# A change to a kernel

A Trainium2 kernel in raw Bass. Each change is traced through the code before it is run; then its result is given, and at the end why.

## The inputs

From the reference program:

~~~python
kernel_name = 'mk_macaron_d1_jaxref_r8_69a1c3'
~~~

The reference program's inputs, by name, type and shape:

~~~text
L0_attn_x: float32 [4, 1024, 128]
L0_attn_Wq: float32 [128, 128]
L0_attn_bq: float32 [128]
L0_attn_Wk: float32 [128, 128]
L0_attn_bk: float32 [128]
L0_attn_Wv: float32 [128, 128]
L0_attn_bv: float32 [128]
L0_attn_Wq2: float32 [128, 128]
L0_attn_bq2: float32 [128]
L0_attn_Wk2: float32 [128, 128]
L0_attn_bk2: float32 [128]
L0_attn_Wv2: float32 [128, 128]
L0_attn_bv2: float32 [128]
L0_attn_Wo: float32 [128, 128]
L0_attn_bo: float32 [128]
L0_attn_gamma: float32 [128]
L0_attn_beta: float32 [128]
L0_ffn_gate_w: float32 [8, 128]
L0_ffn_w1: float32 [8, 128, 512]
L0_ffn_b1: float32 [8, 512]
L0_ffn_w2: float32 [8, 512, 128]
L0_ffn_b2: float32 [8, 128]
~~~

## The kernel

This version passes the check below. Parts that the changes do not touch are left out, as marked.

~~~python
from contextlib import ExitStack
import concourse.bass as bass
from concourse import mybir
P = 128
B, L, D = 4, 1024, 128
E, F, TOPK = 8, 512, 2
H, DH = 16, 8
J = L // P
NC = TOPK * J
PB = 2
NQ = 2 * B // PB
NCP = PB * NC
PAIRS = PB * L * TOPK
FC = F // P
NT = (PAIRS - E) // P + E
# ... lines 16 to 19 left out
PARTS = [(0, 10), (10, 22), (22, 34), (34, NT)]
CUTS = [lo - 3 for lo, _ in PARTS[1:]]
SEL = 256.0
XS = 16.0
EPS_FFN, EPS_ATTN_OUT, EPS_QK = 1e-5, 1e-3, 1e-6
# ... lines 25 to 27 left out
F32, F16, I32 = mybir.dt.float32, mybir.dt.float16, mybir.dt.int32
# ... lines 29 to 31 left out
def macaron(nc, A_x, Wq, bq, Wk, bk, Wv, bv, Wq2, bq2, Wk2, bk2, Wv2, bv2, Wo, bo, gamma, beta,
            gate_w, w1, b1, w2, b2, out):
    with ExitStack() as ctx:
        def sb(name, shape, dt=F32):
            return ctx.enter_context(nc.sbuf_tensor(name, shape, dt))
        def ps(name, shape, dt=F32):
            return ctx.enter_context(nc.psum_tensor(name, shape, dt))
        def sem(name):
            return ctx.enter_context(nc.semaphore(name))
# ... lines 41 to 49 left out
        s_brow_in = sem("brow_in")
        s_blank = sem("blank")
        s_consts = sem("consts")
# ... lines 53 to 77 left out
        s_attn_stats = sem("attn_stats")
# ... lines 79 to 83 left out
        s_logits = sem("logits")
# ... lines 85 to 104 left out
        s_added = sem("added")
        s_half_added = sem("half_added")
        s_ids = sem("ids")
        s_comb = sem("comb")
        s_xa = sem("xa")
# ... lines 110 to 123 left out
        s_oT_ps = sem("oT_ps")
        s_oT_sb = sem("oT_sb")
        s_res_ps = sem("res_ps")
# ... lines 127 to 132 stand in the diff
        x_in = [sem(f"x_in{b}") for b in range(B)]
        blanked = [sem(f"blanked{q}") for q in range(NQ)]
        scattered = [[sem(f"scattered{q}{k}") for k in range(PB)] for q in range(NQ)]
        gathered = [sem(f"gathered{i}") for i in range(2)]
        slots_in = [sem(f"slots_in{k}") for k in range(len(PARTS))]
        y_out = [sem(f"y_out{k}") for k in range(len(PARTS))]
        xs_dram = [nc.dram_tensor(f"xs_dram{q}", [SLOTS, ROW], F16).ap() for q in range(NQ)]
        y_dram = [nc.dram_tensor(f"y_dram{q}", [PAIRS + SLOTS, D], F32).ap() for q in range(NQ)]
        x = sb("x", [P, B * J, D])
        x_flat = x[:].rearrange("p j d -> p (j d)")
        w1_bytes = sb("w1_bytes", [P, E * 2 * F * HALF], U8)
        w2_bytes = sb("w2_bytes", [P, E * 2 * F * HALF], U8)
        w1s, w2s = w1_bytes[:].bitcast(F16), w2_bytes[:].bitcast(F16)
        wraw = sb("wraw", [P, E * F])
        wraw2 = sb("wraw2", [P, E * F])
        b1raw = sb("b1raw", [40, F])
        b1s = sb("b1s", [P, F], F16)
        b1h = sb("b1h", [40, F], F16)
# ... lines 151 to 164 left out
        brow = sb("brow", [P, 5, D])
# ... lines 166 to 169 left out
        ones3 = sb("ones3", [P, P], BF16)
# ... lines 171 to 179 left out
        tnum = sb("tnum", [P, NTP])
        keep = sb("keep", [P, E * NCP])
        minus1 = sb("minus1", [P, 1])
# ... lines 183 to 189 stand in the diff
        zl = sb("zl", [P, 3, B * J, E])
        small = sb("small", [P, 8, B * J])
        masks = sb("masks", [P, E, NCP])
# ... lines 193 to 198 left out
        eidw = sb("eidw", [1, NT])
        eids = sb("eids", [1, NQ * NT], I32)
        posf = sb("posf", [P, 3, NCP], I32)
        posr = sb("posr", [P, NCP])
        rows = sb("rows", [P, NQ, NCP], I32)
        g12 = sb("g12", [P, 2 * B, NC])
        xsort = sb("xsort", [P, NT, ROW], F16)
        xT = sb("xT", [P, 2, 2 * P], F16)
        hh = sb("hh", [P, 2, F], F16)
        hl = sb("hl", [P, 2, F], F16)
        yall = sb("yall", [P, NT, D])
        yg = [wraw2[:, 0:NC * D].rearrange("p (c d) -> p c d", c=NC), sb("yg1", [P, NC, D])[:]]
# ... lines 211 to 229 left out
        numbers = xs[:].bitcast(I32)[:, :, D:D + 1]
        slot_numbers = xsort[:].bitcast(I32)[:, :, D:D + 1]
        later_rows = xs[:].bitcast(F32)[:, 2 * J:, 0:D].rearrange("p (i j) d -> p i j d", i=2)
        AT = [Attention((grid(wraw2[:, NC * D:]), grid(wraw[:, 2 * L:])), wraw[:, 0:2 * L], [LB[i][:] for i in range(4)], 0),
# ... lines 234 to 251 stand in the diff
        def beyond(t):
            return isinstance(t, int) and t >= NT
        block = ctx.enter_context(nc.Block())
        @block.sync
        def _(sp):
            def load_x(b):
                sp.dma_start(xb(b), A_x[b].rearrange("(p j) h -> p j h", j=J)).then_inc(x_in[b], 16)
            for b in range(B):
                load_x(b)
            sp.dma_start(gate_sb[:], gate_w).then_inc(s_gate_in, 16)
            sp.wait_ge(s_blank, 2)
            def blank(q):
                sp.dma_start(xs_dram[q].rearrange("(p t) c -> p t c", t=NT), xsort[:]).then_inc(blanked[q], 16)
            blank(0)
            sp.dma_start(wraw[:].rearrange("p (e f) -> p e f", e=E), w1.rearrange("e p f -> p e f")).then_inc(s_w1_in, 16)
            sp.dma_start(wraw2[:].rearrange("p (e c d) -> p e c d", e=E, c=FC),
                         w2.rearrange("e (c p) d -> p e c d", p=P)).then_inc(s_w2_in, 16)
            for r in (0, 32):
                sp.dma_start(b1raw[r:r + E, :], b1).then_inc(s_b1_in, 16)
                sp.dma_start(b2raw[r:r + E, :], b2).then_inc(s_b2_in, 16)
            for i, w in enumerate((Wq, Wk, Wv)):
                sp.dma_start(wq_sb[:, i, :], w).then_inc(s_wqkv_in, 16)
            for i, w in enumerate((Wq2, Wk2, Wv2)):
                sp.dma_start(wq2_sb[:, i, :], w).then_inc(s_wqkv2_in, 16)
            for i, v in enumerate((bq, bk, bv, bv2)):
                sp.dma_start(bcol[:, i:i + 1], v.rearrange("(p a) -> p a", a=1)).then_inc(s_bcol_in, 16)
            for i, v in enumerate((bq2, bk2, bo, gamma, beta)):
                sp.dma_start(brow[:, i, :], v.rearrange("(a d) -> a d", a=1).broadcast_to([P, D])).then_inc(s_brow_in, 16)
            sp.dma_start(wo_sb[:], Wo).then_inc(s_wo_in, 16)
            for q in range(1, NQ):
                blank(q)
            def load_slots(q):
                for landed in scattered[q]:
                    sp.wait_ge(landed, 16 * NC)
                if q == 0:
                    for k in range(NQ):
                        sp.wait_ge(blanked[k], 16)
                src = xs_dram[q].rearrange("(p t) c -> p t c", t=NT)
                for k, (lo, hi) in enumerate(PARTS):
                    if q:
                        sp.wait_ge(s_xT_ps, NT * (q - 1) + hi)
                        sp.wait_ge(y_out[k], 16 * (hi - lo) * q)
                    sp.dma_start(xsort[:, lo:hi, :], src[:, lo:hi, :]).then_inc(slots_in[k], 16)
            def load_y(i):
                q, k = i // PB, i % PB
# ... lines 297 to 325 stand in the diff
        def _(pool):
            g = nc.gpsimd
            n = 0
            def order(ins):
                nonlocal n
                n += 1
                ins.then_inc(s_consts, 1)
                pool.wait_ge(s_consts, n)
            g.memset(xsort[:].bitcast(I32), 0).then_inc(s_blank, 1)
            pool.wait_ge(s_blank, 1)
            g.iota(slot_numbers, [[1, NT]], base=PAIRS, channel_multiplier=NT).then_inc(s_blank, 1)
            g.memset(xs[:].bitcast(I32)[:, :, D + 1:], 0).then_inc(s_ids, 1)
# ... lines 338 to 357 left out
            def scatter_rows(q, k, choice):
                b = batches(q)[k]
                for j in range(J):
                    c = (k * TOPK + choice) * J + j
                    g.indirect_dma_start(
                        out=xs_dram[q], out_offset=bass.IndirectOffsetOnAxis(ap=rows[:, q, c:c + 1], axis=0),
                        in_=xs[:, b * J + j, :], in_offset=None).then_inc(scattered[q][k], 16)
            def scatter(q):
                pool.wait_ge(s_pos, q + 1)
                pool.wait_ge(s_xs_rows, PB * (q + 1))
                pool.wait_ge(blanked[q], 16)
                for k in range(PB):
                    if q >= 2:
                        pool.wait_ge(scattered[q - 2][k], 16 * NC)
                    number(q, k, 0)
                    scatter_rows(q, k, 0)
                for k in range(PB):
                    pool.wait_ge(scattered[q][k], 16 * J)
                    number(q, k, 1)
                    scatter_rows(q, k, 1)
            def scatter_results(q):
                for (lo, hi), done in zip(PARTS, y_out):
                    for t in range(lo, hi):
                        pool.wait_ge(s_y_sb, q * NT + t + 1)
# ... lines 382 to 392 stand in the diff
            word = pe.alloc_register("experts_of_tiles")
            def setup():
                pe.wait_ge(s_consts, 10)
# ... lines 396 to 407 left out
            def fold_biases():
                pe.wait_ge(s_bcol_in, 16 * 4)
                for i in range(2):
                    mm(LB[3][:, i * D:(i + 1) * D], bcol[:, i:i + 1].broadcast_to([P, P]), wq2_sb[:, i, :], start=True, stop=True)
                mm(LB[3][:, 2 * D:2 * D + 1], wq2_sb[:, 2, :], bcol[:, 2:3], start=True, stop=True).then_inc(s_bf_ps, 1)
            def largest():
# ... lines 414 to 417 left out
                mm(LB[2][:, 0:4], amax_row[:].broadcast_to([4, P]), ident[0:4, 0:4], start=True, stop=True).then_inc(s_largest_all, 1)
            def weights_ready():
                fold()
# ... lines 421 to 427 stand in the diff
                    pe.wait_ge(s_gate_sb, 1)
                for p, b in enumerate(batches(q)):
                    pe.wait_ge(s_xn[p], q + 1)
                    for j in range(J):
                        last = tr(AT[p].bank[j // 4][:, (j % 4) * P:(j % 4 + 1) * P], xn[:, p, j, :], ident[:])
                    last.then_inc(s_xnT_ps, 1)
                for p, b in enumerate(batches(q)):
                    pe.wait_ge(s_xnT_sb[p], q + 1)
                    for j in range(J):
# ... lines 437 to 442 stand in the diff
                last.then_inc(s_prefix, 1)
            def ffn(i):
                g0 = i * NT
                slots = xsort[:].rearrange("p t c -> p (t c)")
                def fetch(t):
                    pe.reg_load(word, eids[0:1, bass.ds(t + g0, 1)])
# ... lines 449 to 451 left out
                def slot_rows(t):
                    return [slots[:, bass.ds(t * ROW + k * D, D)] for k in range(2)]
                def weights(table, e):
                    pick = sel_bytes[:, bass.ds(e * (P * HALF), P * HALF)].bitcast(F16)
                    return pick, [[table[:, bass.ds(e * (2 * F * HALF) + (part * F + c * P) * HALF, P * HALF)].bitcast(F16)
# ... lines 457 to 460 left out
                def turn(t, src):
                    for k in range(2):
                        last = tr(xTp[:, k * P:(k + 1) * P], src[k], ident16[:])
                    last.then_inc(s_xT_ps, 1)
                def up(t, p, pick, w, src):
                    pe.wait_ge(s_xT_sb, t + (g0 + 1))
                    hi, lo = xT[:, p, 0:P], xT[:, p, P:2 * P]
# ... lines 468 to 489 left out
                def one_step(t, p, e_now, e_next):
# ... lines 491 to 494 left out
                    src = slot_rows(t + 2) if not beyond(t + 2) else []
# ... lines 496 to 502 left out
                def step(t, p):
                    e = experts()
                    fetch(t + 1)
                    one_step(t, p, e[0], e[1])
                def two_steps(t):
                    e = experts()
                    one_step(t, 1, e[0], e[1])
                    if not beyond(t + 2):
                        fetch(t + 2)
                    one_step(t + 1, 0, e[1], e[2])
                def part_landed(k):
                    pe.wait_ge(slots_in[k], 16 * (i + 1))
                def first():
                    pe.wait_ge(s_eids, i + 1)
                    if i == 0:
                        pe.wait_ge(s_w1_hi, 1)
                        pe.wait_ge(s_w1_lo, 1)
                        pe.wait_ge(s_b1_lo, 1)
                        pe.wait_ge(s_sel16, 1)
                    part_landed(0)
                    turn(0, slot_rows(0))
                    fetch(0)
                    up(0, 0, *weights(w1_bytes, experts()[0]), slot_rows(1))
                    if i == 0:
# ... lines 527 to 533 stand in the diff
                    return t.bank[j // 4][:, (j % 4) * P:(j % 4 + 1) * P]
                def row(r):
                    return r.unsqueeze(1).broadcast_to([P, 4, D])
                def columns(b, t):
                    pe.wait_ge(s_xa, b + 1)
# ... lines 539 to 541 left out
                def keys_and_queries(b, t):
                    pe.wait_ge(s_xaT_sb, b + 1)
                    for i, bank, done in ((1, 2, s_k_ps), (0, 0, s_q_ps)):
                        for k in range(2):
                            mm(t.bank[bank + k], ones3[:], row(rows3[:, i, :]), start=True, stop=False)
                        for j in range(J):
                            last = mm(tile(t, 4 * bank + j), t.xaT[:, j * P:(j + 1) * P], wf[:, i, :], start=False, stop=(j % 4 == 3))
                        last.then_inc(done, 1)
# ... lines 550 to 558 left out
                def heads(b, t):
                    pe.wait_ge(s_s_sb, b + 1)
                    pe.wait_ge(s_v_sb, b + 1)
                    for j in range(J):
                        last = mm(tile(t, j), t.vT[:, j * P:(j + 1) * P], t.sbd, start=True, stop=True)
                    last.then_inc(s_o_ps, 1)
                def residual(b, t):
                    for k in range(2):
                        mm(t.bank[2 + k], ones3[:], row(rows3[:, 2, :]), start=True, stop=False)
# ... lines 568 to 580 left out
                first, second = [(b, AT[b % 2]) for b in bs]
                for b in (first, second):
                    columns(*b)
                    keys_and_queries(*b)
                for b in (first, second):
                    states_and_values(*b)
                heads(*first)
                heads(*second)
                for b in (first, second):
                    residual(*b)
                    head_columns(*b)
                output(*first)
# ... lines 593 to 600 stand in the diff
                    ffn(job[1])
                elif job[0] == "M":
                    attend(batches(job[1]))
        @block.scalar
        def _(act):
# ... lines 606 to 624 left out
            def normalise(dst, src, lo, last_sem, m=J):
                for j in range(m):
                    last = a(dst[:, j, :], src[:, j, :], ACT.Identity, scale=lnw[:, 5, lo + j:lo + j + 1],
                             bias=lnw[:, 6, lo + j:lo + j + 1])
                if last_sem is not None:
                    last.then_inc(last_sem, 1)
            def evacuate(dst, banks, sem):
# ... lines 632 to 638 stand in the diff
                    act.wait_ge(s_xnT_ps, PB * q - 1)
                    act.wait_ge(s_xs_rows, PB * q - 1)
                normalise(xn[:, 0], xb(b), b * J, s_xn[0])
                high_rows(q, b)
                act.wait_ge(s_xnT_ps, PB * q + 1)
                if q:
# ... lines 645 to 650 stand in the diff
                act.wait_ge(s_z2, q + 1)
                a(small[:, 3, lo:hi], small[:, 2, lo:hi], ACT.Exp).then_inc(s_e2, 1)
            def high_rows(q, b):
                act.wait_ge(s_xn[b % 2], q + 1)
                if q >= 2:
                    act.wait_ge(scattered[q - 2][b % 2], 16 * NC)
                a(xs[:, b * J:(b + 1) * J, 0:D], xn[:, b % 2], ACT.Copy, scale=XS).then_inc(s_xhi, 1)
            def ffn(i):
                g0 = i * NT
                results = yall[:].rearrange("p t c -> p (t c)")
                def high(t, p):
                    act.wait_ge(s_h_ps, t + (g0 + 1))
                    a(hh[:, p, :], hp[p][:], ACT.Relu).then_inc(s_h_hi, 1)
                def part_free(k):
                    if i:
                        act.wait_ge(y_out[k], 16 * (PARTS[k][1] - PARTS[k][0]) * i)
                def result(t):
                    act.wait_ge(s_y_ps, t + (g0 + 1))
                    if isinstance(t, int) and t == 0:
                        part_free(0)
                    a(results[:, bass.ds(t * D, D)], yp[:, 0:D], ACT.Copy, scale=scl[:, 3:4]).then_inc(s_y_sb, 1)
                def step(t, p):
                    if not beyond(t + 1):
                        high(t + 1, 1 - p)
                    result(t)
# ... lines 676 to 685 stand in the diff
                    if b % 2:
                        for (lo, hi), done in zip(PARTS, y_out):
                            act.wait_ge(done, 16 * (hi - lo) * PB)
                    evacuate(t.xaT, t.bank, s_xaT_sb)
                def exponentials(b, t, ready, bank, done):
# ... lines 691 to 693 left out
                    last.then_inc(done, 1)
# ... lines 695 to 704 left out
                def head_columns(b, t):
                    act.wait_ge(s_oT_ps, b + 1)
# ... lines 707 to 713 stand in the diff
                inputs(*first)
                columns(*first)
                of_keys(*first)
                inputs(*second)
                of_queries(*first)
                columns(*second)
                of_keys(*second)
                of_queries(*second)
                for step in (values, head_columns, outputs):
                    step(*first)
# ... lines 724 to 731 stand in the diff
                elif job[0] == "C":
                    ffn(job[1])
                elif job[0] == "M":
                    act.wait_ge(s_bf_sb, 1)
                    attend(batches(job[1]))
        @block.vector
        def _(dve):
            v = nc.vector
            n = 0
            def link(ins):
                nonlocal n
                n += 1
                ins.then_inc(s_dve_order, 1)
                dve.wait_ge(s_dve_order, n)
            def setup():
                v.memset(minus1[:], -1.0)
# ... lines 748 to 755 stand in the diff
                                pick16[:, 32:32 + E].unsqueeze(2).broadcast_to([P, E, P]), ALU.add).then_inc(s_sel16, 1)
            def power(src, dst, by):
                link(v.tensor_scalar(scl[:, src:src + 1], scl[:, src:src + 1], 1e-15, 1e15, ALU.max, ALU.min))
                bits = scl[:].bitcast(U32)
                link(v.tensor_scalar(bits[:, src:src + 1], bits[:, src:src + 1], 0x7F800000, 0x7F800000,
                                     ALU.bitwise_and, ALU.bitwise_xor))
                link(v.tensor_scalar(scl[:, dst:dst + 1], scl[:, src:src + 1], by, None, ALU.mult))
            def split_weights():
# ... lines 764 to 772 left out
                link(v.scalar_tensor_tensor(scl[:, 4:5], scl[:, 8:9], float(D), scl[:, 9:10], ALU.mult, ALU.max))
                power(4, 0, 2.0 ** 8)
                link(v.tensor_scalar(scl[:, 2:3], scl[:, 0:1], XS, None, ALU.mult))
                v.tensor_scalar(scl[:, 6:7], scl[:, 2:3], 1.0 / SEL, None, ALU.mult)
                link(v.scalar_tensor_tensor(scl[:, 5:6], scl[:, 2:3], 2.0 ** -10, scl[:, 11:12], ALU.mult, ALU.mult))
                link(v.tensor_tensor(scl[:, 5:6], scl[:, 5:6], scl[:, 10:11], ALU.max))
                power(5, 1, 2.0 ** 12)
                link(v.tensor_tensor(scl[:, 7:8], scl[:, 1:2], scl[:, 2:3], ALU.mult))
                v.reciprocal(scl[:, 3:4], scl[:, 7:8])
                v.tensor_scalar(scl[:, 12:13], scl[:, 7:8], 1.0 / SEL, None, ALU.mult).then_inc(s_scales, 1)
                def low(dst, raw, scale, high, done):
                    v.scalar_tensor_tensor(dst, raw, scale, high, ALU.mult, ALU.subtract).then_inc(done, 1)
# ... lines 785 to 789 left out
                low(b1s[32:40, :], b1raw[32:40, :], scl[32:40, 6:7], b1h[32:40, :], s_b1_lo)
                dve.wait_ge(s_b2_hi, 1)
# ... lines 792 to 800 stand in the diff
                v.tensor_tensor(W[1], qe, qo, ALU.add)
                v.tensor_tensor(W[2], me, mo, ALU.add)
                link(v.tensor_tensor(W[0], me, mo, ALU.subtract))
# ... lines 804 to 823 stand in the diff
                if q < 2:
                    for k in (b, odd):
                        dve.wait_ge(x_in[k], 16)
                statistics(lambda j: x[:, lo + j, :], lo, m, EPS_FFN, s_route_stats)
# ... lines 828 to 830 left out
                for j in range(J):
                    c = odd * J + j
                    last = v.tensor_scalar(xn[:, 1, j, :], x[:, c, :], lnw[:, 5, c:c + 1], lnw[:, 6, c:c + 1], ALU.mult, ALU.add)
                last.then_inc(s_xn[1], 1)
                dve.wait_ge(s_xnT_ps, i + 1)
                if q:
                    dve.wait_ge(s_logits, i - 1)
                for k in range(2):
                    last = v.tensor_copy(xnT[1][:, k * 512:(k + 1) * 512], AT[1].bank[k])
# ... lines 840 to 845 stand in the diff
                    return a.unsqueeze(2).broadcast_to([P, m, E])
                def mask(k):
                    return masks[:].rearrange("p e (b k j) -> p k b j e", b=PB, k=TOPK)[:, k]
                def by_batch(a):
# ... lines 850 to 856 stand in the diff
                dve.wait_ge(s_zs, q + 1)
                def first_of(eqm, k):
                    link(v.tensor_tensor(eqm, eqm, rev[:].unsqueeze(1).broadcast_to([P, m, E]), ALU.mult))
# ... lines 860 to 875 stand in the diff
                gates = g12[:, PB * q:PB * (q + 1), :]
# ... lines 877 to 900 stand in the diff
                v.tensor_scalar(pf[1], pf[0], 7, None, ALU.logical_shift_right)
                link(v.tensor_scalar(pf[2], pf[0], P - 1, None, ALU.bitwise_and))
                v.scalar_tensor_tensor(rows[:, q, :], pf[2], float(NT), pf[1], ALU.mult, ALU.add).then_inc(s_pos, 1)
            def ffn(i):
                g0 = i * NT
# ... lines 906 to 911 left out
                def first():
                    columns(0, 0)
                    columns(1, 1)
                    low(0, 0)
                def step(t, p):
                    if not beyond(t + 2):
                        columns(t + 2, p)
                    if not beyond(t + 1):
                        low(t + 1, 1 - p)
                def two_steps(t):
                    step(t, 1)
                    step(t + 1, 0)
                def add(j, k):
# ... lines 925 to 958 stand in the diff
                last.then_inc(s_comb, 1)
                dve.wait_ge(s_comb, count)
# ... lines 961 to 969 stand in the diff
                        for k in range(2):
                            last = v.scalar_tensor_tensor(t.qk[:, i, 4 * k:4 * k + 4, :], t.exps[:, 4 * k:4 * k + 4, :], 1.0,
                                                          t.tiles(bank + k), ALU.min, ALU.max)
                        last.then_inc(done, 1)
                def dots(b, t):
                    dve.wait_ge(s_fq, b + 1)
                    dve.wait_ge(s_fk, b + 1)
                    link(v.tensor_tensor(t.tmp[:, 1], t.qk[:, 0], t.qk[:, 1], ALU.mult))
                    link(v.tensor_reduce(t.qks, t.tmp[:, 1].rearrange("p j (h e) -> p j h e", e=DH), AX, ALU.add))
                    link(v.tensor_scalar(t.qks, t.qks, EPS_QK, None, ALU.add))
                    link(v.reciprocal(t.rq, t.qks))
# ... lines 981 to 989 stand in the diff
                        last = v.tensor_tensor(t.tmp[:, 1, 4 * k:4 * k + 4, :].rearrange("p j (h e) -> p (j h) e", e=DH),
                                               t.bank[k].rearrange("p (g e) -> p g e", e=DH),
                                               t.rq[:, 4 * k:4 * k + 4, :].rearrange("p j h -> p (j h)").unsqueeze(2)
                                               .broadcast_to([P, 4 * H, DH]), ALU.mult)
                    last.then_inc(s_o_sb, 1)
                def outputs(b, t):
                    dve.wait_ge(s_wo_ps, b + 1)
                    statistics(lambda j: t.tiles(2 + j // 4)[:, j % 4, :], b * J, J, EPS_ATTN_OUT, s_attn_stats)
# ... lines 998 to 1017 stand in the diff
                dve.wait_ge(s_brow_in, 16 * 5)
                dve.wait_ge(s_bf_ps, 1)
                v.tensor_tensor(bvcol[:], LB[3][:, 2 * D:2 * D + 1], bcol[:, 3:4], ALU.add)
                link(v.scalar_tensor_tensor(rowrest[:, 0:2, :], LB[3][:, 0:2 * D].rearrange("p (i d) -> p i d", i=2), 1.0,
                                            brow[:, 0:2, :], ALU.add, ALU.add))
                link(v.tensor_copy(rowrest[:, 2, :], brow[:, 2, :]))
                for r in (0, 32, 64):
                    link(v.tensor_copy(rowpart[:], rowrest[:]))
                    v.tensor_copy(rows3[r:r + 1], rowpart[r:r + 1])
                    link(v.tensor_tensor(rowrest[:], rowrest[:], rowpart[:], ALU.subtract))
# ... lines 1028 to 1036 stand in the diff
                    ffn(job[1])
                elif job[0] == "M":
# ... lines 1039 to 1045 stand in the diff
    from concourse import mybir as _mybir
    from concourse.bass_utils import run_bass_kernel_spmd as _run
    names = ["L0_attn_" + n for n in ("x", "Wq", "bq", "Wk", "bk", "Wv", "bv", "Wq2", "bq2", "Wk2", "bk2", "Wv2", "bv2",
                                      "Wo", "bo", "gamma", "beta")]
# ... lines 1050 to 1052 left out
    for name in names:
        a = _np.ascontiguousarray(inputs[name])
        arrays[f"in_{name}_dram"] = a
        args.append(nc.dram_tensor(f"in_{name}_dram", a.shape, _mybir.dt.from_np(a.dtype), kind="ExternalInput").ap())
    args.append(nc.dram_tensor("out_dram", (B, L, D), _mybir.dt.float32, kind="ExternalOutput").ap())
# ... lines 1058 to 1060 left out
~~~

## The check

Each version is built for the chip and then run in the instruction-level simulator with its race detector on. The run must end, and the outputs must be finite and agree with the reference within bounds. A version can fail by a data race, a semaphore race, a deadlock, NaN or inf, wrong values, a read of memory that it has not written, or a refusal by the build. The simulator fills memory that was never written with NaN and refuses most reads of bytes that still belong to an earlier tile.

## Change 1, to the kernel above

~~~diff
--- before.py
+++ after.py
@@ -127,6 +127,7 @@
         s_wo_ps = sem("wo_ps")
         s_yn = sem("yn")
         s_x2 = sem("x2")
+        s_beta = sem("beta")
         s_out_stored = sem("out_stored")
         s_xn = [sem("xn_even"), sem("xn_odd")]
         s_xnT_sb = [sem("xnT_sb_even"), sem("xnT_sb_odd")]
@@ -183,7 +184,6 @@
         amax_row = sb("amax_row", [4, 1])
         st = sb("st", [P, B * J, 6])
         lnw = sb("lnw", [P, 8, B * J])
-        lni = sb("lni", [P, B * J], I32)
         xn = sb("xn", [P, 2, J, D])
         xnT_even = sb("xnT_even", [P, L])
         xs = sb("xs", [P, B * J, ROW], F16)
@@ -234,18 +234,23 @@
               Attention((later_rows, grid(yg[1].rearrange("p c d -> p (c d)"))),
                         yall[:].rearrange("p t d -> p (t d)")[:, 0:2 * L], [hp[0][:], hp[1][:], yp[:], xTp[:].bitcast(F32)], 1)]
         xnT = [xnT_even[:], AT[1].xaT]
+        def pairs_place(i):
+            return yall[:, NC:2 * NC, :] if i == 3 else yg[i % PB]
         def xb(b):
             return x[:, b * J:(b + 1) * J, :]
-        PLAN = [("R", 0), ("W",), ("R", 1), ("C", 0), ("C", 1), ("M", 0), ("R", 2), ("M", 1), ("R", 3), ("C", 2), ("C", 3), ("F",)]
+        PLAN = [("N", 0), ("K", 0), ("W",), ("N", 1), ("C", 0), ("C", 1), ("M", 0), ("N", 2), ("K", 2), ("M", 1), ("N", 3),
+                ("C", 2), ("C", 3), ("F",)]
+        ADD_AT = 15
+        BESIDE = 7
         def batches(q):
             return [q % 2 * PB, q % 2 * PB + 1]
-        def steps(engine, first, two_steps, step, at_cut=lambda k: None):
+        def steps(engine, first, two_steps, step, at_cut=lambda k, t: None):
             first()
             step(0, 0)
             starts = [1] + CUTS
             for k, (start, end) in enumerate(zip(starts, CUTS + [NT - 2])):
                 if k:
-                    at_cut(k)
+                    at_cut(k, start)
                 with engine.Fori(start, end - 1, 2) as t:
                     two_steps(t)
             two_steps(NT - 2)
@@ -297,29 +302,28 @@
                 for (lo, hi), done in zip(PARTS, y_out):
                     sp.wait_ge(done, 16 * (hi - lo) * (q + 1))
                 src = y_dram[q][k * L * TOPK:(k + 1) * L * TOPK, :].rearrange("(p c) d -> p c d", c=NC)
-                sp.dma_start(yg[k], src).then_inc(gathered[k], 16)
+                sp.dma_start(pairs_place(i), src).then_inc(gathered[k], 16)
             def store_x(b):
                 sp.dma_start(out[b].rearrange("(p j) h -> p j h", j=J), xb(b)).then_inc(s_out_stored, 16)
             load_slots(0)
             load_slots(1)
             load_y(0)
             load_y(1)
-            sp.wait_ge(s_comb, 1)
+            sp.wait_ge(s_added, J)
             load_y(2)
-            sp.wait_ge(s_x2, 2)
             load_y(3)
             load_slots(2)
             sp.wait_ge(s_x2, 4)
             load_slots(3)
             load_y(4)
             load_y(5)
-            sp.wait_ge(s_added, J)
+            sp.wait_ge(s_added, 2 * J)
             store_x(0)
             store_x(1)
             load_y(6)
             load_y(7)
             for b in (2, 3):
-                sp.wait_ge(s_comb, b + 3)
+                sp.wait_ge(s_comb, b + 1)
                 store_x(b)
             sp.wait_ge(s_out_stored, 16 * B)
         @block.gpsimd
@@ -382,11 +386,22 @@
                         g.indirect_dma_start(
                             out=y_dram[q], out_offset=bass.IndirectOffsetOnAxis(ap=slot_numbers[:, t, :], axis=0),
                             in_=yall[:, t, :], in_offset=None).then_inc(done, 16)
-            for h in range(2):
-                scatter(2 * h)
-                scatter(2 * h + 1)
-                scatter_results(2 * h)
-                scatter_results(2 * h + 1)
+            def beta_added(b):
+                pool.wait_ge(s_brow_in, 16 * 5)
+                pool.wait_ge(s_xa, b + 1)
+                g.tensor_tensor(xb(b), xb(b), brow[:, 4, :].unsqueeze(1).broadcast_to([P, J, D]), ALU.add).then_inc(s_beta, 1)
+            scatter(0)
+            scatter(1)
+            scatter_results(0)
+            scatter_results(1)
+            beta_added(0)
+            beta_added(1)
+            scatter(2)
+            beta_added(2)
+            beta_added(3)
+            scatter(3)
+            scatter_results(2)
+            scatter_results(3)
         @block.tensor
         def _(pe):
             mm, tr = nc.tensor.matmul, nc.tensor.transpose
@@ -421,7 +436,7 @@
                 largest()
                 pe.wait_ge(s_eids, 1)
                 fold_biases()
-            def route(q):
+            def rows_and_logits(q):
                 if q >= 2:
                     pe.wait_ge(s_x2, PB * (q - 1))
                 else:
@@ -437,6 +452,7 @@
                         last = mm(LB[2][:, (b * J + j) * E:(b * J + j + 1) * E], xnT[p][:, j * P:(j + 1) * P], gateT[:],
                                   start=True, stop=True)
                     last.then_inc(s_logits, 1)
+            def choose(q):
                 pe.wait_ge(s_tile_counts, q + 1)
                 for k, lhs in enumerate((tri, ones)):
                     last = mm(LB[3][:, k * E:(k + 1) * E], lhs[:], incl[:, :, NCP - 1], start=True, stop=True)
@@ -527,7 +543,11 @@
                         pe.wait_ge(s_w2_hi, 1)
                         pe.wait_ge(s_b2_lo, 1)
                         pe.wait_ge(s_w2_lo, 1)
-                steps(pe, first, two_steps, step, part_landed)
+                def at_cut(k, t):
+                    if i % 2 == 0 and t == BESIDE:
+                        choose(i + 1)
+                    part_landed(k)
+                steps(pe, first, two_steps, step, at_cut)
             def attend(bs):
                 pe.wait_ge(s_wo_in, 16)
                 def tile(t, j):
@@ -593,8 +613,10 @@
                 output(*second)
             setup()
             for job in PLAN:
-                if job[0] == "R":
-                    route(job[1])
+                if job[0] == "N":
+                    rows_and_logits(job[1])
+                elif job[0] == "K":
+                    choose(job[1])
                 elif job[0] == "W":
                     weights_ready()
                 elif job[0] == "C":
@@ -632,7 +654,7 @@
                 for k in range(2):
                     last = a(dst[:, k * 512:(k + 1) * 512], banks[k][:, :], ACT.Copy)
                 last.then_inc(sem, 1)
-            def route(q):
+            def rows_and_logits(q):
                 b, odd = batches(q)
                 act.wait_ge(s_route_stats, q + 1)
                 if q:
@@ -645,6 +667,8 @@
                     act.wait_ge(s_logits, PB * q - 1)
                 evacuate(xnT[0], AT[0].bank, s_xnT_sb[0])
                 high_rows(q, odd)
+            def choose(q):
+                b, odd = batches(q)
                 act.wait_ge(s_zs, q + 1)
                 lo, hi = b * J, (odd + 1) * J
                 a(zl[:, 1, lo:hi, :], zl[:, 0, lo:hi, :], ACT.Exp).then_inc(s_ez, 1)
@@ -676,10 +700,14 @@
                 def two_steps(t):
                     step(t, 1)
                     step(t + 1, 0)
-                steps(act, lambda: high(0, 0), two_steps, step, part_free)
+                def at_cut(k, t):
+                    if i % 2 == 0 and t == BESIDE:
+                        choose(i + 1)
+                    part_free(k)
+                steps(act, lambda: high(0, 0), two_steps, step, at_cut)
             def attend(bs):
                 def inputs(b, t):
-                    act.wait_ge(s_attn_stats, 2 * bs[0] + b % 2 + 1)
+                    act.wait_ge(s_attn_stats, bs[0] // PB * 3 + 1)
                     normalise(t.tmp[:, 0], xb(b), b * J, s_xa)
                 def columns(b, t):
                     act.wait_ge(s_xaT_ps, b + 1)
@@ -707,7 +735,7 @@
                     act.wait_ge(s_res_ps, b + 1)
                     evacuate(t.xaT, t.bank, s_oT_sb)
                 def outputs(b, t):
-                    act.wait_ge(s_attn_stats, 2 * bs[0] + 2 + b % 2 + 1)
+                    act.wait_ge(s_attn_stats, bs[0] // PB * 3 + 2 + b % 2)
                     for k in range(2):
                         normalise(t.tmp[:, 1, 4 * k:4 * k + 4, :], t.tiles(2 + k), b * J + 4 * k, s_yn if k else None, 4)
                 first, second = [(b, AT[b % 2]) for b in bs]
@@ -724,8 +752,10 @@
                     step(*second)
             setup()
             for job in PLAN:
-                if job[0] == "R":
-                    route(job[1])
+                if job[0] == "N":
+                    rows_and_logits(job[1])
+                elif job[0] == "K":
+                    choose(job[1])
                 elif job[0] == "W":
                     fold()
                     split_weights()
@@ -748,8 +778,8 @@
                 v.memset(b1s[:].bitcast(U32), 0)
                 v.memset(b2s[:].bitcast(U32), 0)
                 v.memset(rows3[:].bitcast(U32), 0)
-                link(v.memset(ones3[:], 1.0))
-                dve.wait_ge(s_consts, 10)
+                v.memset(ones3[:], 1.0)
+            def selectors():
                 v.tensor_copy(ident16[:], ident[:])
                 link(v.tensor_scalar(pick16[:], ident[:, 0:40], SEL, None, ALU.mult))
                 v.tensor_tensor(sel.rearrange("p (e t) -> p e t", e=E), pick16[:, 0:E].unsqueeze(2).broadcast_to([P, E, P]),
@@ -792,9 +822,11 @@
                 low(b2s[32:40, :], b2raw[32:40, :], scl[32:40, 12:13], b2h[32:40, :], s_b2_lo)
                 dve.wait_ge(s_w2_hi, 1)
                 low(by_expert(w2s, 1), wraw2[:].rearrange("p (e f) -> p e f", e=E), scl[:, 1:2], by_expert(w2s, 0), s_w2_lo)
-            def statistics(tile, lo, m, eps, done):
+            def statistics(rows, lo, m, eps, done, tile=lambda: None):
                 for j in range(m):
-                    last = v.bn_stats(st[:, lo + j, :], tile(j))
+                    last = v.bn_stats(st[:, lo + j, :], rows(j))
+                    if j % 4 == 3:
+                        tile()
                 link(last)
                 W = [lnw[:, k, lo:lo + m] for k in range(8)]
                 me, qe, mo, qo = (st[:, lo:lo + m, k] for k in (1, 2, 4, 5))
@@ -804,20 +836,18 @@
                 link(v.scalar_tensor_tensor(W[0], W[0], float(D // 4), W[0], ALU.mult, ALU.mult))
                 link(v.tensor_tensor(W[0], W[0], W[1], ALU.add))
                 link(v.tensor_scalar(W[0], W[0], 1.0 / D, eps, ALU.mult, ALU.add))
-                ib = lni[:, lo:lo + m]
-                link(v.tensor_scalar(ib, W[0].bitcast(I32), 1, None, ALU.logical_shift_right))
-                link(v.tensor_scalar(W[5].bitcast(I32), ib, -1.0, float(0x5F3759DF), ALU.mult, ALU.add))
-                for _ in range(3):
-                    link(v.scalar_tensor_tensor(W[3], W[5], -0.5, W[5], ALU.mult, ALU.mult))
-                    link(v.tensor_tensor(W[3], W[3], W[0], ALU.mult))
-                    link(v.scalar_tensor_tensor(W[5], W[3], 1.5, W[5], ALU.add, ALU.mult))
+                tile()
+                link(v.tensor_scalar(W[5], W[0], -0.5, None, ALU.mult))
+                link(v.scalar_tensor_tensor(W[3], W[5], -0.5, W[5], ALU.mult, ALU.mult))
+                link(v.tensor_tensor(W[3], W[3], W[0], ALU.mult))
+                link(v.scalar_tensor_tensor(W[5], W[3], 1.5, W[5], ALU.add, ALU.mult))
                 v.scalar_tensor_tensor(W[6], W[2], -0.5, W[5], ALU.mult, ALU.mult).then_inc(done, 1)
             def rowsplit(i, b):
                 dve.wait_ge(s_xhi, i + 1)
                 dst = xs[:, b * J:(b + 1) * J, :]
                 v.scalar_tensor_tensor(dst[:, :, D:2 * D], xn[:, b % 2], XS, dst[:, :, 0:D], ALU.mult,
                                        ALU.subtract).then_inc(s_xs_rows, 1)
-            def route(q):
+            def rows_and_logits(q):
                 b, odd = batches(q)
                 i = PB * q + 1
                 lo, hi, m = b * J, (odd + 1) * J, PB * J
@@ -840,6 +870,11 @@
                 last.then_inc(s_xnT_sb[1], 1)
                 rowsplit(i - 1, b)
                 rowsplit(i, odd)
+            def choose(q, tile=lambda: None):
+                b, odd = batches(q)
+                lo, hi, m = b * J, (odd + 1) * J, PB * J
+                if q == 0:
+                    dve.wait_ge(s_consts, 10)
                 def grid(a):
                     return a.rearrange("p (b j) -> p b j", b=PB)
                 def over(a):
@@ -850,7 +885,7 @@
                     return a.rearrange("p (b j) e -> p b j e", b=PB)
                 Z, EZ, T = (zl[:, k, lo:hi, :] for k in range(3))
                 m1, s1, m2, e2, c1, rs = (small[:, k, lo:hi] for k in range(6))
-                dve.wait_ge(s_logits, i + 1)
+                dve.wait_ge(s_logits, PB * (q + 1))
                 lg = LB[2][:, lo * E:hi * E].rearrange("p (j e) -> p j e", e=E)
                 link(v.tensor_reduce(m1, lg, AX, ALU.max))
                 v.tensor_tensor(Z, lg, over(m1), ALU.subtract).then_inc(s_zs, 1)
@@ -860,16 +895,22 @@
                     link(v.tensor_reduce(c1, eqm, AX, ALU.max))
                     link(v.tensor_tensor(mask(k), by_batch(eqm), grid(c1).unsqueeze(3).broadcast_to([P, PB, J, E]), ALU.is_equal))
                 link(v.tensor_scalar(T, Z, 0.0, None, ALU.is_ge))
+                tile()
                 first_of(T, 0)
+                tile()
                 for k in range(PB):
                     last = v.scalar_tensor_tensor(by_batch(T)[:, k], mask(0)[:, k], -3.0e38, by_batch(Z)[:, k], ALU.mult, ALU.add)
                 link(last)
                 v.tensor_reduce(m2, T, AX, ALU.max).then_inc(s_z2, 1)
                 dve.wait_ge(s_z2, q + 1)
+                tile()
                 link(v.tensor_tensor(T, T, over(m2), ALU.is_equal))
                 first_of(T, 1)
+                tile()
                 mf, inf = (t[:].rearrange("p e c -> p (e c)") for t in (masks, incl))
                 v.tensor_tensor_scan(inf, keep[:], mf, 0.0, ALU.mult, ALU.add).then_inc(s_tile_counts, 1)
+                for _ in range(BESIDE - 3):
+                    tile()
                 dve.wait_ge(s_ez, q + 1)
                 link(v.tensor_reduce(s1, EZ, AX, ALU.add))
                 link(v.reciprocal(rs, s1))
@@ -877,24 +918,29 @@
                 v.tensor_scalar(gates[:, :, 0:J], grid(rs), 0.5, None, ALU.mult)
                 dve.wait_ge(s_e2, q + 1)
                 v.scalar_tensor_tensor(gates[:, :, J:NC], grid(rs), 0.5, grid(e2), ALU.mult, ALU.mult)
+                tile()
                 dve.wait_ge(s_prefix, q + 1)
                 C = [cnt[:, k, :] for k in range(5)]
                 v.tensor_copy(C[4], LB[3][:, 0:E])
                 link(v.tensor_tensor(cmp[:], LB[3][:, E:2 * E].unsqueeze(2).broadcast_to([P, E, ET]),
                                      thr[:].unsqueeze(1).broadcast_to([P, E, ET]), ALU.is_gt))
+                tile()
                 link(v.tensor_reduce(C[0], cmp[:], AX, ALU.add))
                 link(v.tensor_tensor_scan(C[1], ones[:, 0:E], C[0], 0.0, ALU.mult, ALU.add))
                 v.scalar_tensor_tensor(C[2], C[0], -float(P), C[4], ALU.mult, ALU.add)
+                tile()
                 link(v.tensor_tensor(cmpt[:], cnt[0:1, 1, :].unsqueeze(1).broadcast_to([1, NTP, E]),
                                      tnum[0:1, :].unsqueeze(2).broadcast_to([1, NTP, E]), ALU.is_le))
                 v.scalar_tensor_tensor(C[3], C[1], float(P), C[2], ALU.mult, ALU.add)
                 link(v.tensor_reduce(eidf[:], cmpt[:], AX, ALU.add))
+                tile()
                 v.tensor_scalar(eidf[:], eidf[:], float(E - 1), None, ALU.min)
                 link(v.tensor_tensor(mpos[:], incl[:], C[3].unsqueeze(2).broadcast_to([P, E, NCP]), ALU.add))
                 v.scalar_tensor_tensor(eidw[:], eidf[:, 2:NT + 2], float(E), eidf[:, 1:NT + 1], ALU.mult, ALU.add)
                 link(v.tensor_tensor(mpos[:], mpos[:], masks[:], ALU.mult))
                 v.scalar_tensor_tensor(eids[:, q * NT:(q + 1) * NT], eidw[:], float(E), eidf[:, 0:NT], ALU.mult, ALU.add)\
                     .then_inc(s_eids, 1)
+                tile()
                 pf = [posf[:, k, :] for k in range(3)]
                 link(v.tensor_reduce(posr[:], mpos[:].rearrange("p e c -> p c e"), AX, ALU.add))
                 link(v.tensor_scalar(pf[0], posr[:], -1.0, float(SLOTS - 1), ALU.add, ALU.min))
@@ -925,34 +971,49 @@
                     for b in range(PB):
                         xt = x_flat[:, bass.ds(j * D + b * J * D, D)]
                         yt = yg[b].rearrange("p c d -> p (c d)")[:, bass.ds(j * (TOPK * D) + k * D, D)]
-                        last = v.scalar_tensor_tensor(xt, yt, g12[:, B + b, bass.ds(j + k * J, 1)], xt, ALU.mult, ALU.add)
+                        last = v.scalar_tensor_tensor(xt, yt, g12[:, i // 2 * B + b, bass.ds(j + k * J, 1)], xt, ALU.mult, ALU.add)
                     return last
-                if i < NQ - 1:
-                    steps(dve, first, two_steps, step)
+                def range_of(start, end):
+                    with dve.Fori(start, end - 1, 2) as t:
+                        two_steps(t)
+                first()
+                step(0, 0)
+                t = 1
+                def tile():
+                    nonlocal t
+                    step(t, t % 2)
+                    t += 1
+                if i % 2 == 0:
+                    choose(i + 1, tile)
+                    if t % 2 == 0:
+                        tile()
+                    range_of(t, NT - 2)
                 else:
-                    first()
-                    step(0, 0)
-                    start = CUTS[1]
-                    with dve.Fori(1, start - 1, 2) as t:
-                        two_steps(t)
+                    range_of(1, ADD_AT)
                     for b in range(PB):
-                        dve.wait_ge(gathered[b], 16 * (B // PB + 1))
+                        dve.wait_ge(gathered[b], 16 * (i // 2 * PB + 1))
                     with dve.Fori(0, J) as j:
                         add(j, 0).then_inc(s_half_added, 1)
-                        step(j * 2 + start, 1)
-                        dve.wait_ge(s_half_added, j + 1)
+                        step(j * 2 + ADD_AT, 1)
+                        dve.wait_ge(s_half_added, j + (i // 2 * J + 1))
                         add(j, 1).then_inc(s_added, 1)
-                        step(j * 2 + (start + 1), 0)
-                    with dve.Fori(start + 2 * J, NT - 3, 2) as t:
-                        two_steps(t)
-                    two_steps(NT - 2)
+                        step(j * 2 + (ADD_AT + 1), 0)
+                    t = ADD_AT + PB * J
+                    if i == 1:
+                        dve.wait_ge(s_added, J)
+                        statistics(lambda j: x[:, j, :], 0, PB * J, EPS_FFN, s_attn_stats, tile)
+                        if t % 2 == 0:
+                            tile()
+                    if t < NT - 2:
+                        range_of(t, NT - 2)
+                two_steps(NT - 2)
             def combine(i, count):
                 b = i % B
                 dve.wait_ge(gathered[i % 2], 16 * (i // 2 + 1))
                 for k in range(TOPK):
                     for j in range(J):
                         c = k * J + j
-                        last = v.scalar_tensor_tensor(xb(b)[:, j, :], yg[i % 2][:, j * TOPK + k, :], g12[:, i, c:c + 1], xb(b)[:, j, :],
+                        last = v.scalar_tensor_tensor(xb(b)[:, j, :], pairs_place(i)[:, j * TOPK + k, :], g12[:, i, c:c + 1], xb(b)[:, j, :],
                                                       ALU.mult, ALU.add)
                     if k == 0:
                         link(last)
@@ -961,9 +1022,6 @@
             def attend(bs):
                 for landed in scattered[1]:
                     dve.wait_ge(landed, 16 * NC)
-                def inputs(b, t):
-                    combine(b, b + 1)
-                    statistics(lambda j: xb(b)[:, j, :], b * J, J, EPS_FFN, s_attn_stats)
                 def features(b, t):
                     for i, ready, bank, done in ((1, s_ek, 2, s_fk), (0, s_eq, 0, s_fq)):
                         dve.wait_ge(ready, b + 1)
@@ -981,9 +1039,7 @@
                 def states(b, t):
                     dve.wait_ge(s_s_ps, b + 1)
                     v.tensor_tensor(t.sbd, t.bank[2][:, 0:P], headmask[:], ALU.mult).then_inc(s_s_sb, 1)
-                betab, gammab = (brow[:, k, :].unsqueeze(1).broadcast_to([P, J, D]) for k in (4, 3))
-                def beta_added(b, t):
-                    link(v.tensor_tensor(xb(b), xb(b), betab, ALU.add))
+                gammab = brow[:, 3, :].unsqueeze(1).broadcast_to([P, J, D])
                 def heads(b, t):
                     dve.wait_ge(s_o_ps, b + 1)
                     for k in range(2):
@@ -998,20 +1054,24 @@
                 def residual(b, t):
                     dve.wait_ge(s_yn, b + 1)
                     link(v.tensor_tensor(t.tmp[:, 1], t.tmp[:, 1], gammab, ALU.mult))
+                    dve.wait_ge(s_beta, b + 1)
                     v.tensor_tensor(xb(b), xb(b), t.tmp[:, 1], ALU.add).then_inc(s_x2, 1)
                     dve.wait_ge(s_x2, b + 1)
                 first, second = [(b, AT[b % 2]) for b in bs]
-                inputs(*first)
-                inputs(*second)
+                if bs[0]:
+                    statistics(lambda j: x[:, PB * J + j, :], PB * J, PB * J, EPS_FFN, s_attn_stats)
                 features(*first)
                 dots(*first)
-                beta_added(*first)
-                beta_added(*second)
                 features(*second)
                 states(*first)
                 dots(*second)
                 states(*second)
-                for step in (heads, outputs, residual):
+                heads(*first)
+                heads(*second)
+                if not bs[0]:
+                    combine(2, 1)
+                    combine(3, 2)
+                for step in (outputs, residual):
                     step(*first)
                     step(*second)
             def fold_biases():
@@ -1028,9 +1088,12 @@
                 v.tensor_copy(rows3[64:65], rowpart[64:65]).then_inc(s_bf_sb, 1)
             setup()
             for job in PLAN:
-                if job[0] == "R":
-                    route(job[1])
+                if job[0] == "N":
+                    rows_and_logits(job[1])
+                elif job[0] == "K":
+                    choose(job[1])
                 elif job[0] == "W":
+                    selectors()
                     split_weights()
                     fold_biases()
                 elif job[0] == "C":
@@ -1039,7 +1102,7 @@
                     attend(batches(job[1]))
                 else:
                     for b in batches(NQ - 1):
-                        combine(B + b, b + B - 1)
+                        combine(B + b, b + 1)
 def kernel(**inputs):
     import numpy as _np
     import concourse.bacc as _bacc
~~~

### Trace

**Step 1. The hunks.**
- New `s_beta`; `lni` removed.
- `pairs_place(3)` sends one gather to `yall` tiles 16..31. `PLAN` splits "R" into "N" and "K"; `at_cut` now receives the start tile.
- SP: `load_y` targets and the waits on `s_added`, `s_x2`, `s_comb`.
- Pool: `beta_added(b)` adds `brow[:, 4]` to x; scatter order changed.
- PE and ACT: `choose` split out, run at cut 7 of ffn 0 and 2; ACT thresholds on `s_attn_stats` changed.
- DVE: `selectors` split from setup; `statistics` computes its scale differently and calls `tile`; `choose` calls `tile`; ffn adds pairs in 1 and 3; attend reordered.

**Step 2. Does `choose` inside ffn(0) deadlock?** NT = 4088 // 128 + 8 = 39, so CUTS = [7, 19, 31]. PE and ACT run tiles 0..6, then `choose(1)`. DVE runs tile 0, then tiles 1..4 inside `choose`, having issued `s_zs`, `s_z2` and `s_tile_counts` by then. It goes on with tiles 5..8 before `wait_ge(s_ez, 2)`. DVE tile 5 does `columns(7)` and `low(6)`, which PE and ACT need for tile 6. Tile 6 does `columns(8)`, `low(7)`, fed by PE's tile 6 and ACT's `high(7)`. Tile 7 wants `columns(9)`, `low(8)`, which come after PE's and ACT's `choose`; those wait on `s_tile_counts`, `s_zs` and `s_z2`, all already issued. No cycle. Five more tiles, 9..13, leave t = 14; the even branch makes it 15. `range_of(15, 37)` runs 15..36 and `two_steps(37)` ends at 38. All 39 tiles are covered once.

**Step 3. Odd ffn.** `range_of(1, 15)` covers 1..14; the add loop covers 15 at j = 0, 21 and 22 at j = 3, and 29, 30 at j = 7. For i = 1, t = 31: `statistics` over 16 rows calls `tile` at j = 3, 7, 11, 15 (31..34) and once more (35), so t = 36, made 37. For i = 3, `range_of(31, 37)`. Both end with `two_steps(37)`. The waits `gathered >= 16 * (i // 2 * 2 + 1)` are 16 and 48; loads 0, 2, 4 go to `gathered[0]` and 1, 3, 5 to `gathered[1]`, so 48 is the third load. `g12` index for i = 3 is 4 + b, the rows `choose(2)` wrote. `s_half_added` waits j + 1, then j + 9. These agree.

**Step 4. `s_attn_stats`.** Increments: 1 in ffn(1), 2 and 3 in outputs of batches 0, 1, 4 at attend(2, 3), 5 and 6 in its outputs. ACT waits 1, then 2 and 3; 4, then 5 and 6. They match.

**Step 5. Can DVE now overwrite `later_rows` while scatter(1) still reads?** AT[1]'s `qk` lies in `xs` rows 16..31. DVE's `features` in attend follows DVE's wait on `gathered`. SP issues `load_y(0)` after `load_slots(1)`, whose `sp.wait_ge(landed, 16 * NC)` covers both parts of `scattered[1]`. That wait orders the DMA reads before the write.

**Step 6. `yall` and `yg` for the new gathers.** `load_y(2)` into `yg[0]` follows `s_added >= 8`, the last read of it. `load_y(3)` writes `yall` tiles 16..31 after every `y_out` of q = 1; AT[1] occupies only columns 0..2047, tiles 0..15. `combine(3)` reads it in attend(0, 1), and ACT's ffn(2) results come later, since they need DVE's `choose(2)`. `load_y(4)` and `load_y(5)` follow `s_x2 >= 4`; `load_y(6)` and `load_y(7)` follow `s_added >= 16`. Final `s_comb` counts 3 and 4 match `b + 1`.

**Step 7. Pool's beta.** It adds into `xb(b)` after `s_xa >= b + 1`, ACT's last normalise read of that batch, which itself follows DVE's statistics. DVE's next write to the batch stands behind `dve.wait_ge(s_beta, b + 1)`. `combine(2)` and `combine(3)` touch batches 2 and 3 while beta works on 0 and 1. Both operands are SBUF, legal for Pool. Pool stands at `beta_added(0)` only after `scatter_results(1)`, so `load_y(2)` and `load_y(3)` are not blocked. `scatter(3)` waits for `choose(3)` in ffn(2), before which M 1 has finished; no cycle.

**Step 8. PSUM under `choose`.** It uses LB[2] and LB[3]. DVE's `fold_biases` read of LB[3] precedes its `s_tile_counts` 2. Job M 0 with AT[0]'s banks starts after ffn(1), while choose(1) ends in ffn(0). The inner code of left-out ffn lines cannot be checked, but the printed ones use `hp`, `yp`, `xTp`. No collision appears.

**Step 9. The setup link.** `ones3`'s memset lost its link; the next link in N 0's statistics is later in the same queue and precedes the writes in `fold_biases`. `ident` is read after `dve.wait_ge(s_consts, 10)` in `choose(0)`, which precedes `selectors`. Closed.

**Step 10. The new scale in `statistics`.** W[0] holds variance plus eps after `1.0 / D, eps, ALU.mult, ALU.add`. The removed lines formed a bit-trick guess of its inverse square root (0x5F3759DF) and three Newton rounds. The new ones are `v.tensor_scalar(W[5], W[0], -0.5, None, ALU.mult)` and one Newton round. Does the first line produce a guess of the inverse root? It multiplies: W[5] = -0.5·v. An exponent of -0.5 would suit a power operator, but the operator is `ALU.mult`.

With v = 1: W[5] = -0.5; W[3] = (-0.5)(-0.5)(-0.5) = -0.125; times W[0] is -0.125; W[5] = (1.5 - 0.125)(-0.5) = -0.6875. The right value is 1. With v = 4: W[5] = -2, W[3] = -2, then -8, giving (-6.5)(-2) = 13 against 0.5. With v = 0.01: about -0.0075 against 10. No later line repairs W[5]; W[6] is formed from it and `normalise` takes `lnw[:, 5]` as its scale.

**Step 11. The effect.** For variance near 1 the normalised rows are negated and shrunk, so logits change sign, the wrong experts are picked, and the attention inputs flip too. Every batch passes through this. Does it become inf? An `xs` row in fp16 would need about 4096 before XS, which takes a variance far from 1; the features are clamped by `ALU.min` 1.0, and `qks` carries EPS_QK. Input magnitudes are not printed, so overflow stays possible but less likely than finite wrong numbers.

**Step 12. Weighing.** The traced waits, counts and buffers of the new overlap all close, so the run should reach its end. The multiplication by -0.5 in place of an inverse root is certain on every schedule. The forecast is finite but wrong outputs, with inf from a large variance as the smaller risk.

Verdict before the run: it gives wrong values (chance of passing: 3 in 100).

### Result

The version produced NaN or inf.

~~~text
NonfiniteError: st has 2009 nonfinite elements, 98.095703125%
~~~

## Trying a fix

Step 10 found it: `W[5]` gets `ALU.mult` by -0.5. The message's 2009 are 98.095703125% of 2048, a 128 by 16 view of `st`; `ffn(1)`'s `statistics` is the first over computed rows. The repair needs a true power.

~~~diff
--- before.py
+++ after.py
@@ -838,5 +838,5 @@
                 link(v.tensor_scalar(W[0], W[0], 1.0 / D, eps, ALU.mult, ALU.add))
                 tile()
-                link(v.tensor_scalar(W[5], W[0], -0.5, None, ALU.mult))
+                link(v.tensor_scalar(W[5], W[0], -0.5, None, ALU.pow))
                 link(v.scalar_tensor_tensor(W[3], W[5], -0.5, W[5], ALU.mult, ALU.mult))
                 link(v.tensor_tensor(W[3], W[3], W[0], ALU.mult))
~~~

`W[5]` becomes `W[0]` to the power -0.5, and the one Newton round that follows leaves a correct root in place, so the normalised rows stay bounded and fit fp16. No wait, count or buffer changes. The risks are that the operator is named or treated differently by the build, and that the non-finite stop hid an ordering fault in the new overlap; the traced counts close, so both weigh little. Chance of passing: 88 in 100.

The patched version was refused by the build.

~~~text
DOES NOT COMPILE: (TensorScalarPtr: I-7103)Source Kernel "kernel:"File "kernel.py",line 840 [INTERNAL_ERROR] [NCC_IXCG864] ISA check failed
 6# 0x000055B92062459B in bin/walrus_driver
[cut]
~~~

### A second try, on top of the first

The run shows the first try's patch fell short: line 840 is the patched `tensor_scalar` with `ALU.pow`, and the build rejects that instruction with NCC_IXCG864 "ISA check failed" (the trace ends with "[cut]"). Nothing ran, so the earlier diagnosis was not contradicted: `ALU.mult` by -0.5 gives no guess of an inverse root. This repair supplies that guess with instructions the build has already accepted on this engine. The removed lines did so: shift the bits of `W[0]` right by one, subtract from 0x5F3759DF, then three Newton rounds, since that guess is too coarse for one. `lni` need not return: `W[3]` holds nothing before the first Newton line, so its bits can take the shifted integer, which is read before that line overwrites it.

~~~diff
--- before.py
+++ after.py
@@ -838,8 +838,10 @@
                 link(v.tensor_scalar(W[0], W[0], 1.0 / D, eps, ALU.mult, ALU.add))
                 tile()
-                link(v.tensor_scalar(W[5], W[0], -0.5, None, ALU.pow))
-                link(v.scalar_tensor_tensor(W[3], W[5], -0.5, W[5], ALU.mult, ALU.mult))
-                link(v.tensor_tensor(W[3], W[3], W[0], ALU.mult))
-                link(v.scalar_tensor_tensor(W[5], W[3], 1.5, W[5], ALU.add, ALU.mult))
+                link(v.tensor_scalar(W[3].bitcast(I32), W[0].bitcast(I32), 1, None, ALU.logical_shift_right))
+                link(v.tensor_scalar(W[5].bitcast(I32), W[3].bitcast(I32), -1.0, float(0x5F3759DF), ALU.mult, ALU.add))
+                for _ in range(3):
+                    link(v.scalar_tensor_tensor(W[3], W[5], -0.5, W[5], ALU.mult, ALU.mult))
+                    link(v.tensor_tensor(W[3], W[3], W[0], ALU.mult))
+                    link(v.scalar_tensor_tensor(W[5], W[3], 1.5, W[5], ALU.add, ALU.mult))
                 v.scalar_tensor_tensor(W[6], W[2], -0.5, W[5], ALU.mult, ALU.mult).then_inc(done, 1)
             def rowsplit(i, b):
~~~

The guess and its three rounds are the arithmetic of the version that passed, with the same operators and dtypes, so the build should take them and the root should be right. `W[3]` is linked between its integer write, its read and its reuse, and no memory is added. What remains open is whether the new overlap of `choose`, the pair additions and Pool's `beta_added` hides an ordering fault or wrong sums; the traced waits and counts close. Chance of passing: 87 in 100.

The patched version passed the check.

The patched version passed, so the patch cures the fault; it was not run on a chip. It gives up the single Newton round but leaves the other parts of the change, the removal of `lni` included. The run does not show which `statistics` call met the nonfinite values of `st`: naming `ffn(1)` remains an inference from `PLAN`. The first try's sentence that the repair needs a true power was wrong: a guess from the bits of `W[0]` and three Newton rounds serve as well. No other printed line needs the same repair.

## Why change 1 failed

The rule comes from the code: `normalise` takes `W[5]` as its scale, and a Newton round improves a positive guess that is not far above the inverse root; a single round suffices from a guess close to it. Before the change, the shifted bits and `0x5F3759DF` gave such a guess for any ordinary variance, and three rounds refined it.

With the multiplication, one round gives -0.5v(1.5 - v³/8), about v⁴/16 for large v. At v = 16 the scale is 4084, so a row value one standard deviation (4) from the mean becomes 16336, and 16 times that exceeds fp16 in `xs`. If the conversion does not clamp, the high part is then inf, and the low part, a finite value minus inf, the opposite infinity. One normalisation can therefore be enough; the inputs' size is not printed and the message names `st`, not `xs`, so the path actually taken is not settled.

A chip would execute the same multiply and be harmed too (not run).

The trace in hindsight. Step 10 found the right lines and its numbers hold. Step 11 went wrong in turning them into "finite". It had the row limit of about 4096, yet never set the new scale against it: a variance of 16 already gives a row value of 16336 at one standard deviation. That is not so far from 1 that inf could be ranked below wrong values while the inputs' size was unknown.

It also leaned on "the features are clamped by `ALU.min` 1.0". That is false. The printed line ends `1.0, t.tiles(bank + k), ALU.min, ALU.max)`: the minimum bounds only the exponential, and the maximum with the projection lets any large positive value through. `EPS_QK` keeps a divisor from zero; it does not limit growth.

To carry over. When a normalisation's scale is replaced by something that grows with the variance, carry its result through the fp16 copies and any next normalisation before choosing between wrong values and inf, and read which operand a `min`/`max` pair really bounds.
